# A change to a kernel

A Trainium2 kernel in raw Bass. Each change is traced through the code before it is run; then its result is given, and at the end why.

## The inputs

The reference program's inputs, by name, type and shape:

~~~text
L0_attn_x: float32 [16, 256, 128]
L0_attn_qkv_w: float32 [128, 384]
L0_attn_qkv_b: float32 [384]
L0_attn_out_w: float32 [128, 128]
L0_attn_out_b: float32 [128]
L0_attn_g_attn: float32 [128]
L0_attn_b_attn: float32 [128]
L0_attn_g1: float32 [128]
L0_attn_b1: float32 [128]
L0_attn_g2: float32 [128]
L0_attn_b2: float32 [128]
L0_attn_w_ctx: float32 [128, 128]
L0_attn_w_x: float32 [128, 128]
L0_attn_b_inl: float32 [128]
L0_attn_ff_w1: float32 [128, 512]
L0_attn_ff_b1: float32 [512]
L0_attn_ff_w2: float32 [512, 128]
L0_attn_ff_b2: float32 [128]
L0_ffn_up: float32 [8, 256, 128]
L0_ffn_gate: float32 [8, 256, 128]
L0_ffn_down: float32 [8, 128, 256]
L0_ffn_router: float32 [8, 128]
L0_ffn_w_up_s: float32 [256, 128]
L0_ffn_w_gate_s: float32 [256, 128]
L0_ffn_w_down_s: float32 [128, 256]
L0_c: float32 [16, 128]
L0_wmod: float32 [128, 768]
L1_attn_Wp: float32 [128, 40]
L1_attn_bp: float32 [40]
L1_attn_Wv: float32 [128, 128]
L1_attn_Wo: float32 [128, 128]
L1_ffn_router_w: float32 [128, 8]
L1_ffn_up_w: float32 [7, 128, 512]
L1_ffn_gate_w: float32 [7, 128, 512]
L1_ffn_down_w: float32 [7, 512, 128]
L1_ffn_shared_up_w: float32 [128, 512]
L1_ffn_shared_gate_w: float32 [128, 512]
L1_ffn_shared_down_w: float32 [512, 128]
L1_c: float32 [16, 128]
L1_wmod: float32 [128, 768]
~~~

## The kernel

This version passes the check below. Parts that the changes do not touch are left out, as marked.

~~~python
import concourse.bass as bass
from concourse import mybir
from contextlib import ExitStack
FP32 = mybir.dt.float32
BF16 = mybir.dt.bfloat16
ALU = mybir.AluOpType
ACT = mybir.ActivationFunctionType
AX_X = mybir.AxisListType.X
P = 128
BATCH, SEQ, D = 16, 256, 128
TOK = BATCH * SEQ
CH = 512
NCH = TOK // CH
BPC = CH // SEQ
# ... lines 15 to 18 left out
STEPS, DT = 8, 0.1
EPS = 1e-5
# ... lines 21 to 26 stand in the diff
    with ctx:
        def sb(name, shape, dt=FP32):
            return ctx.enter_context(nc.sbuf_tensor(name, shape, dt))
# ... lines 30 to 36 stand in the diff
        V = N
        ident = sb("ident", [P, P])
        identb = sb("identb", [P, P], BF16)
        center = sb("center", [P, P])
        meanm = sb("meanm", [P, P])
        maskqk = sb("maskqk", [P, P], BF16)
# ... lines 43 to 50 stand in the diff
        wx = sb("wx", [P, D])
        wxs = sb("wxs", [P, D])
        w1 = sb("w1", [P, FF])
        w2 = sb("w2", [P, FF // P, D])
# ... lines 55 to 62 left out
        gab = sb("gab", [P, 4, BATCH])
# ... lines 64 to 67 left out
        region = sb("region", [P, 2 * (E0 + 1) * HID0])
        va = region[:, 0:4 * HEADS0 * 64].rearrange("p (a n h c) -> p a n h c", a=2, n=2, c=64)
        va1 = region[:, 0:4 * HEADS1 * 64].rearrange("p (a n h c) -> p a n h c", a=2, n=2, c=64)
        up0 = region[:, 0:(E0 + 1) * HID0].rearrange("p (e h) -> p e h", e=E0 + 1)
        gate0 = region[:, (E0 + 1) * HID0:].rearrange("p (e h) -> p e h", e=E0 + 1)
        down0 = sb("down0", [P, E0 + 1, HID0 // P, D])
        rw0 = sb("rw0", [P, 8])
        up1 = H[:, 0:(E1 + 1) * HID1].rearrange("p (e h) -> p e h", e=E1 + 1)
        gate1 = ATT[:, 0:(E1 + 1) * HID1].rearrange("p (e h) -> p e h", e=E1 + 1)
        down1 = XS[:, 0:(E1 + 1) * HID1].rearrange("p (e j d) -> p e j d", e=E1 + 1, d=D)
        rw1 = sb("rw1", [P, 8])
        sqb = sb("sqb", [P, 4, CH])
        rsb = sb("rsb", [P, 4, CH])
        xnb = sb("xnb", [P, 4, CH])
        nb = sb("nb", [P, 2, SEQ])
        qm = sb("qm", [P, 2, 4, SEQ])
        kf = sb("kf", [P, 2, SEQ])
        mneg = sb("mneg", [P, 2, 4])
        pr = sb("pr", [P, 2, 6 * P])
# ... lines 87 to 89 left out
        lf, lw = qm[:, :, 0:2, :], qm[:, :, 2:4, :]
        zb = sb("zb", [P, 2 * HEADS1 * DEPTH])
# ... lines 92 to 103 stand in the diff
            return cols[:, n:n + 1]
        ld_x, ld_c, ld_a, ld_b, ld_m0, ld_l1, ld_m1 = [sem(f"ld_{n}") for n in ("x", "c", "a", "b", "m0", "l1", "m1")]
        credit = sem("credit")
        mod_silu, mod_ps, mod_done, mod_step = sem("mod_silu"), sem("mod_ps"), sem("mod_done"), sem("mod_step")
        ln_cen, ln_sq, ln_var, ln_lv, ln_rs, ln_xn, ln_out = [sem("ln_" + n) for n in ("cen", "sq", "var", "lv", "rs", "xn", "out")]
        a_nb, a_qkps, a_qsb, a_vps, a_va = [sem("a_" + n) for n in ("nb", "qkps", "qsb", "vps", "va")]
        a_s, a_mx, a_p, a_t, a_ptd, a_pta, a_av = [sem("a_" + n) for n in ("s", "mx", "p", "t", "ptd", "pta", "av")]
        a_ln, a_rec, a_on, a_pj, a_att, a_h = [sem("a_" + n) for n in ("ln", "rec", "on", "pj", "att", "h")]
# ... lines 112 to 122 stand in the diff
        LN_PSC, LN_PSV = 0, 4
# ... lines 124 to 133 stand in the diff
                             (meanm, a["meanm"])):
                sp.dma_start(dst[...], src).then_inc(ld_c, 16)
            for t in range(4):
                s = slice(t * TOK // 4, (t + 1) * TOK // 4)
                sp.dma_start(X[:, s], a["xT"][:, s]).then_inc(ld_x, 16)
            for dst, src in ((wqkv, a["wqkv"]), (wout, a["wout"]), (vb, a["vb"]), (qmask, a["qmask"]),
                             (ident, a["ident"]), (identb, a["identb"]), (maskqk, a["maskqk"])):
                sp.dma_start(dst[...], src).then_inc(ld_a, 16)
# ... lines 142 to 163 stand in the diff
        def _(pe):
            def ln(call, src):
                with pe.Fori(0, 2) as i:
                    for pair in range(2):
# ... lines 168 to 172 left out
                        for k in (2 * pair, 2 * pair + 1):
                            t = 8 * call + i * 4 + k
                            pe.wait_ge(ln_sq, t + 1)
# ... lines 176 to 181 stand in the diff
                for m in range(6):
                    c = (l * 6 + m) * BATCH
                    last = nc.tensor.matmul(PS[:, 7, c:c + BATCH], wmod[:, l, m * D:(m + 1) * D], sc[:, l, :],
# ... lines 185 to 189 left out
            pe.wait_ge(ln_out, LNO + 8)
            ln(LN_ATTN, H)
            pe.wait_ge(ln_out, LNO + 16)
# ... lines 193 to 304 left out
            pe.wait_ge(ln_out, LNO + 32)
            with pe.Fori(0, NCH // 2) as i:
                for k in range(2):
# ... lines 308 to 313 left out
                    for j in range(FF // P):
                        pe.wait_ge(f_g, t * 4 + j + 5)
                        last = nc.tensor.matmul(PS[:, 4 + k, :], w2[:, j, :], sqb[:, j, :],
# ... lines 317 to 373 stand in the diff
            def project_zv(b, par):
                pe.wait_ge(b_nb, b + 1)
                if not (type(b) is int and b == 0):
# ... lines 377 to 461 left out
            pe.wait_ge(ln_out, LNO + 56)
            pe.wait_ge(ld_m1, 64)
            moe(MOE[1])
        @block.scalar
        def _(act):
# ... lines 467 to 473 stand in the diff
                with act.Fori(0, 2) as i:
                    for pair in range(2):
                        for k in (2 * pair, 2 * pair + 1):
                            t = 8 * call + i * 4 + k
                            act.wait_ge(ln_cen, t + 1)
                            nc.scalar.activation(sqb[:, k, :], PS[:, LN_PSC + k, :], ACT.Square).then_inc(ln_sq, 1)
# ... lines 480 to 536 left out
            with act.Fori(0, STEPS) as n:
                for c in range(NCH):
# ... lines 539 to 541 left out
                    nc.scalar.activation(sqb[:, c % 4, :], PS[:, c, :], ACT.Tanh, bias=col(C_INL)).then_inc(i_u, 1)
            ln(LN_G2)
            with act.Fori(0, NCH // 2) as i:
                for k in range(2):
                    t = i * 2 + k
                    for j in range(FF // P):
                        act.wait_ge(f_h, t * 4 + j + 1)
                        if j == 0:
# ... lines 550 to 566 stand in the diff
            def exp_z(b):
                act.wait_ge(b_z, b + 1)
                nc.scalar.activation(ez[:, :], zb[:, :], ACT.Exp, scale=-1.0).then_inc(b_ez, 1)
            def copy_sums(b, par):
                act.wait_ge(b_w, b + 1)
                nc.scalar.activation(lw[:, par, :, :].rearrange("p g t -> p (g t)"), PS[:, 5, :], ACT.Copy).then_inc(b_lw, 1)
            def exps1(U, u):
# ... lines 574 to 576 left out
                nc.scalar.activation(pT[:, ub, 4:6, :].rearrange("p n q -> p (n q)"), PS[:, s + 1, 0:SEQ], ACT.Exp,
                                     scale=1.0 / DEPTH).then_inc(b_p, 1)
# ... lines 579 to 606 left out
        def _(dve):
            nc.vector.sem_inc(ln_xn, 4)
            nc.vector.sem_inc(ln_out, LNO)
            nc.vector.sem_inc(i_v, 4)
# ... lines 611 to 620 stand in the diff
            dve.wait_ge(mod_step, 1)
            for l in range(2):
                for n, m in ((0, 2), (1, 5)):
                    nc.vector.tensor_scalar(gsg[:, 2 * l + n, :], mod[:, l, m, :], 0.0, 2.0, ALU.is_ge, ALU.mult)
# ... lines 625 to 631 left out
            nc.vector.tensor_scalar(gsg[:, :, :], gsg[:, :, :], -1.0, None, ALU.add).then_inc(mod_step, 1)
# ... lines 633 to 635 left out
            def ln(call, dst, scale, shift):
# ... lines 637 to 730 left out
            dve.wait_ge(i_h, 1)
            ln(LN_G2, N, col(C_G2), col(C_B2))
            with dve.Fori(0, NCH // 2) as i:
                for k in range(2):
                    t = i * 2 + k
                    dve.wait_ge(f_y, t + 2)
                    nc.vector.scalar_tensor_tensor(out=H[:, bass.ds(t * CH, CH)], in0=PS[:, 4 + k, :], scalar=col(C_FB2),
                                                   in1=H[:, bass.ds(t * CH, CH)], op0=ALU.add, op1=ALU.add).then_inc(f_hy, 1)
                    dve.wait_ge(f_hy, t + 3)
                    for b in range(BPC):
                        c = t * BPC + b
                        last = nc.vector.scalar_tensor_tensor(
                            out=X[:, bass.ds(c * SEQ, SEQ)], in0=H[:, bass.ds(c * SEQ, SEQ)], scalar=gab[:, 0, bass.ds(c, 1)],
# ... lines 744 to 811 stand in the diff
                dve.wait_ge(b_zv, b + 1)
                nc.vector.tensor_tensor(zb[:, :], PS[:, 4, 0:80], bp[:, :, :].rearrange("p n z -> p (n z)"), ALU.add).then_inc(b_z, 1)
# ... lines 814 to 818 left out
            def leaves(b):
                dve.wait_ge(b_ez, b + 1)
                L = b * 6
                nc.vector.tensor_scalar(ez[:, :], ez[:, :], 1.0, None, ALU.add).then_inc(b_st, 1)
# ... lines 823 to 877 left out
        def _(pool):
# ... lines 879 to 904 left out
            pool.wait_ge(ln_out, LNO + 24)
            with pool.Fori(0, STEPS) as n:
                for c in range(NCH):
# ... lines 908 to 910 left out
                    pool.wait_ge(i_v, t + 1)
# ... lines 912 to 930 stand in the diff
            stage1(1, 1)
            with pool.Fori(0, BATCH // 2 - 1) as i:
# ... lines 933 to 935 left out
def kernel(**inputs):
# ... lines 937 to 943 left out
    arr = {}
# ... lines 945 to 967 left out
    up = np.concatenate([g["L0_ffn_up"], g["L0_ffn_w_up_s"][None]], 0)
    gate = np.concatenate([g["L0_ffn_gate"], g["L0_ffn_w_gate_s"][None]], 0)
    down = np.concatenate([g["L0_ffn_down"], g["L0_ffn_w_down_s"][None]], 0)
# ... lines 971 to 974 left out
    up = np.concatenate([g["L1_ffn_up_w"], g["L1_ffn_shared_up_w"][None]], 0)
    gate = np.concatenate([g["L1_ffn_gate_w"], g["L1_ffn_shared_gate_w"][None]], 0)
    down = np.concatenate([g["L1_ffn_down_w"], g["L1_ffn_shared_down_w"][None]], 0)
# ... lines 978 to 981 left out
    arr["wp"] = g["L1_attn_Wp"]
    arr["bp"] = np.broadcast_to(g["L1_attn_bp"], (P, 2, HEADS1 * DEPTH))
    arr["wv1"] = g["L1_attn_Wv"]
# ... lines 985 to 992 stand in the diff
        arrays[n + "_dram"] = v
        args[n] = nc.dram_tensor(n + "_dram", v.shape, mybir.dt.from_np(v.dtype), kind="ExternalInput").ap()
    args["out"] = nc.dram_tensor("out_dram", (D, TOK), FP32, kind="ExternalOutput").ap()
# ... lines 996 to 998 left out
~~~

## The check

Each version is built for the chip and then run in the instruction-level simulator with its race detector on. The run must end, and the outputs must be finite and agree with the reference within bounds. A version can fail by a data race, a semaphore race, a deadlock, NaN or inf, wrong values, a read of memory that it has not written, or a refusal by the build. The simulator fills memory that was never written with NaN and refuses most reads of bytes that still belong to an earlier tile.

## Change 1, to the kernel above

~~~diff
--- before.py
+++ after.py
@@ -21,6 +21,9 @@
 E0, HID0 = 8, 256
 E1, HID1, R1 = 7, 512, 8
 ALPHA = 2.0
+TILES = TOK // P
+SLOTS = TILES + 7
+ROW = D + 2
 SQ = P // 32
 def adaln_kernel(nc, a):
     ctx = ExitStack()
@@ -30,7 +33,7 @@
         def sem(name):
             return ctx.enter_context(nc.semaphore(name))
         X = sb("X", [P, TOK])
-        H = sb("H", [P, TOK])
+        H = sb("H", [P, TILES * ROW])
         N = sb("N", [P, TOK])
         ATT = sb("ATT", [P, TOK])
         XS = sb("XS", [P, TOK])
@@ -43,8 +46,13 @@
         maskkq = sb("maskkq", [P, P], BF16)
         qmask = sb("qmask", [P, 4])
         prefix = sb("prefix", [P, P])
-        sel = sb("sel", [8, 8 * P])
-        rank = sb("rank", [P, 4 * 8])
+        before = sb("before", [P, P])
+        ones = sb("ones", [P, P])
+        rank = sb("rank", [P, 8])
+        upto = sb("upto", [P, 8, 8])
+        tile_starts = sb("tile_starts", [P, 40])
+        tile_ids = sb("tile_ids", [P, 40])
+        token_ids = sb("token_ids", [P, TILES], mybir.dt.int32)
         wqkv = sb("wqkv", [P, 3 * D])
         wout = sb("wout", [P, D])
         wctx = sb("wctx", [P, D])
@@ -92,12 +100,21 @@
         ez = sb("ez", [P, 2 * HEADS1 * DEPTH])
         pq = sb("pq", [P, 2 * HEADS1, DEPTH, 2])
         levels = [None, None] + [sb(f"level{d}", [P, 2 * HEADS1, 2 ** d]) for d in range(2, DEPTH + 1)]
-        ncb = xnb[:, 0, :]
-        lsb = sb("lsb", [P, 4, 8])
-        cand = sb("cand", [P, 4, 8])
-        rtop = sb("rtop", [P, 3, 4])
-        ohw = sb("ohw", [P, 4, 8])
-        ohT = sb("ohT", [8, CH])
+        def table(x, n):
+            return x[:, n * 256:(n + 1) * 256].rearrange("p (t e) -> p t e", e=8)
+        qm_flat = qm[:, :, :, :].rearrange("p a g t -> p (a g t)")
+        pr_flat = pr[:, :, :].rearrange("p a t -> p (a t)")
+        lgt, less, expl, cand, onehot, cnt_a, cnt_b = [table(qm_flat, n) for n in range(7)]
+        steps8 = pr_flat[:, 0:320]
+        place = table(pr_flat, 2)
+        small = sb("small", [P, 8, 40])
+        pos = sb("pos", [P, TILES], mybir.dt.int32)
+        eid = sb("eid", [P, 40], mybir.dt.int32)
+        slot_in = sb("slot_in", [P, 4, ROW])
+        slot_out = nb[:, :, :].rearrange("p a (b d) -> p (a b) d", d=D)
+        rows = [H[:, :].rearrange("p (t c) -> p t c", c=ROW), region[:, 0:TILES * ROW].rearrange("p (t c) -> p t c", c=ROW)]
+        sorted_rows = [nc.dram_tensor(f"sorted_rows{l}", (SLOTS * P, ROW), FP32) for l in range(2)]
+        token_rows = [nc.dram_tensor(f"token_rows{l}", (TOK + SLOTS * P, D), FP32) for l in range(2)]
         PS = ctx.enter_context(nc.psum_tensor("PS", [P, 8, CH], FP32))
         C_QB, C_KB, C_OUTB, C_GA, C_BA, C_G1, C_B1, C_G2, C_B2, C_INL, C_FB2 = range(11)
         def col(n):
@@ -112,11 +129,17 @@
         i_p, i_u, i_d, i_v, i_x, i_h, i_z, i_w = [sem("i_" + n) for n in ("p", "u", "d", "v", "x", "h", "z", "w")]
         f_h, f_g, f_y, f_hy, f_x = [sem("f_" + n) for n in ("h", "g", "y", "hy", "x")]
         b_nb, b_zv, b_z, b_va, b_ez, b_lv, b_lt, b_lf, b_w, b_lw, b_st = [
-            sem("b_" + n) for n in ("nb", "zv", "z", "va", "ez", "lv", "lt", "lf", "w", "lw", "st")]
+            sem("b_" + n) for n in ("nb", "zv", "z", "va", "ez", "lv", "logits", "lf", "w", "lw", "st")]
         b_s, b_p, b_av, b_ln, b_rec, b_on, b_pj, b_x = [
             sem("b_" + n) for n in ("s", "p", "av", "ln", "rec", "on", "pj", "x")]
-        m_nc, m_lg, m_st, m_ex, m_oh, m_ohT, m_ohs, m_bc, m_xm, m_u, m_sg, m_hm, m_dn, m_x = [
-            sem("m_" + n) for n in ("nc", "lg", "st", "ex", "oh", "ohT", "ohs", "bc", "xm", "u", "sg", "hm", "dn", "x")]
+        RS = [{n: sem(f"r{l}_{n}") for n in (
+            "staged", "xt", "xt_sb", "logits", "logits_sb", "exp", "onehot", "counts", "step", "pos",
+            "fill", "dispatched", "s_up", "s_silu", "s_hidden", "s_sum", "s_x",
+            "xk", "xf", "up", "silu", "hidden", "ht", "hf", "down", "y", "back", "x")} for l in range(2)]
+        for l in range(2):
+            RS[l]["load"] = [sem(f"r{l}_load{n}") for n in range(4)]
+            RS[l]["sent"] = [sem(f"r{l}_sent{n}") for n in range(4)]
+            RS[l]["rows"] = [sem(f"r{l}_rows{n}") for n in range(2)]
         st_out = sem("st_out")
         va_ones = sem("va_ones")
         block = ctx.enter_context(nc.Block())
@@ -124,10 +147,10 @@
         A_PST, A_PSO, A_PSM = 4, 6, 7
         LN_MODA0, LN_ATTN, LN_G1, LN_G2, LN_MODB0, LN_MODA1, LN_MODB1 = range(7)
         LNO = 4
-        J0, J1 = (E0 + 1) * (HID0 // P), (E1 + 1) * (HID1 // P)
-        MOE = [dict(l=0, E=E0, NH=HID0 // P, up=up0, gate=gate0, down=down0, rw=rw0, J=J0, j0=0, e0=0, ln=LN_MODB0),
-               dict(l=1, E=E1, NH=HID1 // P, up=up1, gate=gate1, down=down1, rw=rw1, J=J1, j0=NCH * J0, e0=NCH * E0,
-                    ln=LN_MODB1)]
+        LD_M0 = 11 * 16
+        MOE = [dict(l=0, E=E0, NH=HID0 // P, HID=HID0, up=up0, gate=gate0, down=down0, rw=rw0, cap=E0 - 1, ln=LN_MODB0),
+               dict(l=1, E=E1, NH=HID1 // P, HID=HID1, up=up1, gate=gate1, down=down1, rw=rw1, cap=E1 - 1, ln=LN_MODB1)]
+        LOADS = [(SLOTS - r + 3) // 4 for r in range(4)]
         @block.sync
         def _(sp):
             for dst, src in ((cT, a["cT"]), (wmod, a["wmod"]), (cols, a["cols"]), (center, a["center"]),
@@ -142,22 +165,56 @@
             for dst, src in ((wctx, a["wctx"]), (wx, a["wx"]), (w1, a["w1"]), (w2, a["w2"]), (b1c, a["b1c"])):
                 sp.dma_start(dst[...], src).then_inc(ld_b, 16)
             for dst, src in ((down0, a["down0"]), (rw0, a["rw0"]),
-                             (sel, a["sel"]), (rank, a["rank"])):
+                             (rank, a["rank"]), (before, a["before"]), (ones, a["ones"]), (upto, a["upto"]),
+                             (tile_starts, a["tile_starts"]), (tile_ids, a["tile_ids"]), (token_ids, a["token_ids"])):
                 sp.dma_start(dst[...], src).then_inc(ld_m0, 16)
             for dst, src in ((wp, a["wp"]), (bp, a["bp"]), (wv1, a["wv1"]), (wo1, a["wo1"]), (prefix, a["prefix"]),
                              (maskkq, a["maskkq"])):
                 sp.dma_start(dst[...], src).then_inc(ld_l1, 16)
             sp.dma_start(rw1[:, :], a["rw1"]).then_inc(ld_m1, 16)
+            for l in range(2):
+                sp.dma_start(sorted_rows[l][:, :], a["empty_rows"]).then_inc(RS[l]["fill"], 16)
             sp.wait_ge(a_av, 8 * BATCH)
             for dst, src in ((up0, a["up0"]), (gate0, a["gate0"])):
                 sp.dma_start(dst, src).then_inc(ld_m0, 16)
             sp.wait_ge(i_h, 1)
             for dst, src in ((gate1, a["gate1"]), (down1, a["down1"])):
                 sp.dma_start(dst, src).then_inc(ld_m1, 16)
-            sp.wait_ge(f_x, NCH)
+            def tiles(l):
+                q = RS[l]
+                sp.wait_ge(q["dispatched"], 16 * TILES)
+                def load(i, off):
+                    k, r = i * 4 + off, off % 4
+                    if off >= 4:
+                        sp.wait_ge(q["xk"], k - 3)
+                        sp.wait_ge(q["y"], k - 3)
+                        sp.wait_ge(q["sent"][r], (i + off // 4) * 16)
+                    sp.dma_start(slot_in[:, r, :], sorted_rows[l][bass.ds(k * P, P), :]).then_inc(q["load"][r], 16)
+                for k in range(4):
+                    load(0, k)
+                with sp.Fori(0, (SLOTS - 4) // 4) as i:
+                    for u in range(4):
+                        load(i, 4 + u)
+                for k in range(4 + (SLOTS - 4) // 4 * 4, SLOTS):
+                    load(0, k)
+            def returned(l):
+                q = RS[l]
+                for r in range(4):
+                    sp.wait_ge(q["sent"][r], 16 * LOADS[r])
+                with sp.Fori(0, NCH // 2) as i:
+                    for k in range(2):
+                        t = i * 2 + k
+                        sp.wait_ge(q["back"], t + 1)
+                        sp.dma_start(sqb[:, k, :].rearrange("p (n d) -> p n d", d=D),
+                                     token_rows[l][bass.ds(t * CH, CH), :].rearrange("(n p) d -> p n d", p=P)
+                                     ).then_inc(q["rows"][k], 16)
+            tiles(0)
             sp.dma_start(up1, a["up1"]).then_inc(ld_m1, 16)
+            returned(0)
+            tiles(1)
+            returned(1)
             with sp.Fori(0, NCH) as t:
-                sp.wait_ge(m_x, NCH + t + 2)
+                sp.wait_ge(RS[1]["x"], t + 3)
                 sp.dma_start(a["out"][:, bass.ds(t * CH, CH)], X[:, bass.ds(t * CH, CH)]).then_inc(st_out, 16)
             sp.wait_ge(st_out, 16 * NCH)
         @block.tensor
@@ -176,6 +233,9 @@
                             pe.wait_ge(ln_lv, t + 1)
                             nc.tensor.matmul(PS[:, LN_PSV + k % 2, :], meanm[:, :], sqb[:, k, :],
                                              start=True, stop=True).then_inc(ln_var, 1)
+            for l in range(2):
+                for n in ("xt", "back"):
+                    nc.tensor.sem_inc(RS[l][n], 2)
             pe.wait_ge(ld_c, 80)
             pe.wait_ge(mod_silu, 1)
             for l in range(2):
@@ -317,57 +377,126 @@
                                                 start=(j == 0), stop=(j == FF // P - 1))
                     last.then_inc(f_y, 1)
             def moe(c):
-                E, NH, J, l = c["E"], c["NH"], c["J"], c["l"]
-                up, gate, down = c["up"], c["gate"], c["down"]
-                with pe.Fori(0, NCH) as t:
-                    T = t + NCH * l
-                    pe.wait_ge(m_nc, T + 1)
-                    pe.wait_ge(m_ohs, T + 1)
-                    for n in range(4):
-                        last = nc.tensor.matmul(PS[:, 7, n * 8:(n + 1) * 8], ncb[:, n * P:(n + 1) * P], c["rw"][:, :],
-                                                start=True, stop=True)
-                    last.then_inc(m_lg, 1)
-                    def broadcast(e):
-                        q = c["e0"] + t * E + e
-                        if e == 0:
-                            pe.wait_ge(m_oh, T + 1)
-                            for n in range(4):
-                                last = nc.tensor.transpose(PS[0:8, 7, n * P:(n + 1) * P], ohw[:, n, :], ident[:, :])
-                            last.then_inc(m_ohT, 1)
-                            pe.wait_ge(m_ohs, T + 2)
-                        pe.wait_ge(m_xm, q + 1)
-                        nc.tensor.matmul(PS[:, 5 + e % 2, :], sel[:, e * P:(e + 1) * P], ohT[:, :],
-                                         start=True, stop=True).then_inc(m_bc, 1)
-                    def sum_down(j):
-                        pe.wait_ge(m_hm, c["j0"] + t * J + j + 3)
-                        e, hb = order[j]
-                        m = nc.tensor.matmul(PS[:, 4, :], down[:, e, hb, :], rsb[:, j % 2, :],
-                                             start=(j == 0), stop=(j == J - 1))
-                        if j == J - 1:
-                            m.then_inc(m_dn, 1)
-                    order = [(E, hb) for hb in range(NH)] + [(e, hb) for e in range(E) for hb in range(NH)]
-                    for j, (e, hb) in enumerate(order):
-                        jj = c["j0"] + t * J + j
-                        if e < E and hb == 0:
-                            pe.wait_ge(m_xm, c["e0"] + t * E + e + 3)
-                        pe.wait_ge(m_sg, jj + 1)
-                        nc.tensor.matmul(PS[:, j % 2, :], gate[:, e, hb * P:(hb + 1) * P], ncb, start=True, stop=True)
-                        pe.wait_ge(m_hm, jj + 1)
-                        nc.tensor.matmul(PS[:, 2 + j % 2, :], up[:, e, hb * P:(hb + 1) * P],
-                                         ncb if e == E else xnb[:, 1 + e % 2, :], start=True, stop=True).then_inc(m_u, 1)
-                        if e == E and hb == NH - 1:
-                            broadcast(0)
-                        if e < E and hb == 0 and e + 1 < E:
-                            broadcast(e + 1)
-                        if j:
-                            sum_down(j - 1)
-                    sum_down(J - 1)
+                E, NH, HID, l = c["E"], c["NH"], c["HID"], c["l"]
+                up, gate, down, q = c["up"], c["gate"], c["down"], RS[c["l"]]
+                up_f = up.rearrange("p e h -> p (e h)")
+                gate_f = gate.rearrange("p e h -> p (e h)")
+                down_f = (down[:, :, :, :] if l == 0 else down).rearrange("p e j d -> p (e j d)")
+                with pe.Fori(0, NCH // 2) as i:
+                    for k in range(2):
+                        t = i * 2 + k
+                        x = xnb[:, k, :]
+                        pe.wait_ge(q["staged"], t + 1)
+                        pe.wait_ge(q["logits_sb"], t + 1)
+                        for n in range(4):
+                            last = nc.tensor.matmul(PS[:, 4 + k, n * 8:(n + 1) * 8], x[:, n * P:(n + 1) * P],
+                                                    c["rw"][:, :], start=True, stop=True)
+                        last.then_inc(q["logits"], 1)
+                        pe.wait_ge(q["xt_sb"], t + 1)
+                        for n in range(4):
+                            last = nc.tensor.transpose(PS[:, 2 + k, n * P:(n + 1) * P], x[:, n * P:(n + 1) * P], ident[:, :])
+                        last.then_inc(q["xt"], 1)
+                pe.wait_ge(q["onehot"], 1)
+                oh = onehot.rearrange("p t e -> p (t e)")
+                nc.tensor.matmul(PS[:, 6, 0:256], before[:, :], oh, start=True, stop=True)
+                nc.tensor.matmul(PS[:, 7, 0:256], ones[:, :], oh, start=True, stop=True).then_inc(q["counts"], 1)
+                def shared_down(t, hb):
+                    j = t * NH + hb
+                    pe.wait_ge(q["s_hidden"], j + 3)
+                    if hb == 0 and not (type(t) is int and t == 0):
+                        pe.wait_ge(q["s_x"], t)
+                    m = nc.tensor.matmul(PS[:, 4, :], down[:, E, hb, :], rsb[:, hb % 2, :], start=(hb == 0), stop=(hb == NH - 1))
+                    if hb == NH - 1:
+                        m.then_inc(q["s_sum"], 1)
+                def shared(t, first):
+                    x = N[:, bass.ds(t * CH, CH)]
+                    for hb in range(NH):
+                        j = t * NH + hb
+                        pe.wait_ge(q["s_silu"], j + 1)
+                        nc.tensor.matmul(PS[:, hb % 2, :], gate[:, E, hb * P:(hb + 1) * P], x, start=True, stop=True)
+                        pe.wait_ge(q["s_hidden"], j + 1)
+                        nc.tensor.matmul(PS[:, 2 + hb % 2, :], up[:, E, hb * P:(hb + 1) * P], x,
+                                         start=True, stop=True).then_inc(q["s_up"], 1)
+                        if hb:
+                            shared_down(t, hb - 1)
+                        elif not first:
+                            shared_down(t - 1, NH - 1)
+                pe.wait_ge(q["xt_sb"], NCH + 2)
+                pe.wait_ge(q["logits_sb"], NCH + 2)
+                shared(0, True)
+                with pe.Fori(1, NCH) as t:
+                    shared(t, False)
+                shared_down(NCH - 1, NH - 1)
+                def expert(k):
+                    return pe.value_load(eid[0:1, bass.ds(k, 1)], min_val=0, max_val=c["cap"])
+                def turn(i, off):
+                    k, r = i * 4 + off, off % 4
+                    pe.wait_ge(q["load"][r], (i + off // 4 + 1) * 16)
+                    if off:
+                        pe.wait_ge(q["xf"], k)
+                    nc.tensor.transpose(PS[:, 7, 0:P], slot_in[:, r, 0:D], ident[:, :]).then_inc(q["xk"], 1)
+                def gate_up(i, off):
+                    k, b = i * 4 + off, off % 2
+                    e = expert(k)
+                    pe.wait_ge(q["xf"], k + 1)
+                    if off >= 2:
+                        pe.wait_ge(q["silu"], k - 1)
+                    nc.tensor.matmul(PS[:, b, 0:HID], xnb[:, b, 0:P], gate_f[:, bass.ds(e * HID, HID)], start=True, stop=True)
+                    if off >= 2:
+                        pe.wait_ge(q["hidden"], k - 1)
+                    nc.tensor.matmul(PS[:, 2 + b, 0:HID], xnb[:, b, 0:P], up_f[:, bass.ds(e * HID, HID)],
+                                     start=True, stop=True).then_inc(q["up"], 1)
+                def turn_hidden(i, off):
+                    k, b = i * 4 + off, off % 2
+                    pe.wait_ge(q["hidden"], k + 1)
+                    if off >= 2:
+                        pe.wait_ge(q["hf"], k - 1)
+                    for n in range(NH):
+                        last = nc.tensor.transpose(PS[:, 4 + b, n * P:(n + 1) * P], rsb[:, b, n * P:(n + 1) * P], ident[:, :])
+                    last.then_inc(q["ht"], 1)
+                def sum_down(i, off):
+                    k, b = i * 4 + off, off % 2
+                    e = expert(k)
+                    pe.wait_ge(q["hf"], k + 1)
+                    if off >= 1:
+                        pe.wait_ge(q["y"], k)
+                    for n in range(NH):
+                        last = nc.tensor.matmul(PS[:, 6, 0:D], rsb[:, 2 + b, n * P:(n + 1) * P],
+                                                down_f[:, bass.ds(e * (NH * D) + n * D, D)], start=(n == 0), stop=(n == NH - 1))
+                    last.then_inc(q["down"], 1)
+                def slot(i, off):
+                    if off < SLOTS:
+                        gate_up(i, off)
+                    if 1 <= off <= SLOTS:
+                        turn_hidden(i, off - 1)
+                    if off >= 2:
+                        sum_down(i, off - 2)
+                    if off < SLOTS - 1:
+                        turn(i, off + 1)
+                pe.wait_ge(q["pos"], 1)
+                pe.wait_ge(q["s_x"], NCH)
+                turn(0, 0)
+                for k in range(3):
+                    slot(0, k)
+                with pe.Fori(0, (SLOTS - 3) // 4 - 1) as i:
+                    for u in range(4):
+                        slot(i, 3 + u)
+                for k in range(SLOTS - 4, SLOTS + 2):
+                    slot(0, k)
+                with pe.Fori(0, NCH // 2) as i:
+                    for k in range(2):
+                        t = i * 2 + k
+                        pe.wait_ge(q["rows"][k], i * 16 + 16)
+                        pe.wait_ge(q["x"], t + 1)
+                        for n in range(4):
+                            last = nc.tensor.transpose(PS[:, k, n * P:(n + 1) * P], sqb[:, k, n * P:(n + 1) * P], ident[:, :])
+                        last.then_inc(q["back"], 1)
             pe.wait_ge(f_x, NCH)
             ln(LN_MODB0, X)
             pe.wait_ge(ln_out, LNO + 40)
-            pe.wait_ge(ld_m0, 96)
+            pe.wait_ge(ld_m0, LD_M0)
             moe(MOE[0])
-            pe.wait_ge(m_x, NCH + 1)
+            pe.wait_ge(RS[0]["x"], NCH + 2)
             ln(LN_MODA1, X)
             pe.wait_ge(ln_out, LNO + 48)
             pe.wait_ge(ld_l1, 96)
@@ -467,7 +596,9 @@
             nc.scalar.sem_inc(ln_lv, 2)
             nc.scalar.sem_inc(f_g, 4)
             nc.scalar.sem_inc(credit, 1)
-            nc.scalar.sem_inc(m_sg, 2)
+            for l in range(2):
+                nc.scalar.sem_inc(RS[l]["xt_sb"], 2)
+                nc.scalar.sem_inc(RS[l]["s_silu"], 2)
             act.wait_ge(ld_c, 80)
             nc.scalar.activation(sc[:, :, :], cT[:, :, :], ACT.Silu).then_inc(mod_silu, 1)
             def ln(call):
@@ -550,17 +681,58 @@
                             act.wait_ge(f_y, t + 1)
                         nc.scalar.activation(sqb[:, j, :], PS[:, j, :], ACT.Gelu, bias=b1c[:, j:j + 1]).then_inc(f_g, 1)
             def moe(c):
-                J, l = c["J"], c["l"]
-                with act.Fori(0, NCH) as t:
-                    T = t + NCH * l
-                    for j in range(J):
-                        jj = c["j0"] + t * J + j
-                        if l and j == 0:
-                            act.wait_ge(m_st, 4 * NCH + 5 * t + 2)
-                            nc.scalar.activation(cand[:, :, :], lsb[:, :, :], ACT.Exp).then_inc(m_ex, 1)
-                        act.wait_ge(m_u, jj + 1)
-                        act.wait_ge(m_hm, jj + 1)
-                        nc.scalar.activation(sqb[:, j % 2, :], PS[:, j % 2, :], ACT.Silu).then_inc(m_sg, 1)
+                NH, HID, l, q = c["NH"], c["HID"], c["l"], RS[c["l"]]
+                act.wait_ge(ln_out, LNO + 8 * c["ln"] + 8)
+                with act.Fori(0, NCH // 2) as i:
+                    for k in range(2):
+                        t = i * 2 + k
+                        act.wait_ge(q["xt"], t + 3)
+                        nc.scalar.activation(rows[l][:, bass.ds(t * 4, 4), 0:D], PS[:, 2 + k, :].rearrange("p (n d) -> p n d", d=D),
+                                             ACT.Copy).then_inc(q["xt_sb"], 1)
+                if l:
+                    act.wait_ge(q["step"], 2)
+                    nc.scalar.activation(expl, less, ACT.Exp).then_inc(q["exp"], 1)
+                def shared(t):
+                    for hb in range(NH):
+                        j = t * NH + hb
+                        act.wait_ge(q["s_up"], j + 1)
+                        act.wait_ge(q["s_hidden"], j + 1)
+                        nc.scalar.activation(sqb[:, hb % 2, :], PS[:, hb % 2, :], ACT.Silu).then_inc(q["s_silu"], 1)
+                with act.Fori(0, NCH // 4) as i:
+                    for k in range(4):
+                        shared(i * 4 + k)
+                def copy_x(i, off):
+                    k, b = i * 4 + off, off % 2
+                    act.wait_ge(q["xk"], k + 1)
+                    nc.scalar.activation(xnb[:, b, 0:P], PS[:, 7, 0:P], ACT.Copy).then_inc(q["xf"], 1)
+                def silu(i, off):
+                    k, b = i * 4 + off, off % 2
+                    act.wait_ge(q["up"], k + 1)
+                    if off >= 2:
+                        act.wait_ge(q["hidden"], k - 1)
+                    nc.scalar.activation(sqb[:, b, 0:HID], PS[:, b, 0:HID], ACT.Silu).then_inc(q["silu"], 1)
+                def weight(i, off):
+                    k, r = i * 4 + off, off % 4
+                    act.wait_ge(q["down"], k + 1)
+                    if off:
+                        act.wait_ge(q["sent"][r], (i + off // 4) * 16)
+                    nc.scalar.activation(slot_out[:, r, :], PS[:, 6, 0:D], ACT.Copy,
+                                         scale=slot_in[:, r, D + 1:D + 2]).then_inc(q["y"], 1)
+                def slot(i, off):
+                    if off < SLOTS:
+                        silu(i, off)
+                    if off >= 2:
+                        weight(i, off - 2)
+                    if off < SLOTS - 1:
+                        copy_x(i, off + 1)
+                copy_x(0, 0)
+                for k in range(3):
+                    slot(0, k)
+                with act.Fori(0, (SLOTS - 3) // 4 - 1) as i:
+                    for u in range(4):
+                        slot(i, 3 + u)
+                for k in range(SLOTS - 4, SLOTS + 2):
+                    slot(0, k)
             ln(LN_MODB0)
             moe(MOE[0])
             ln(LN_MODA1)
@@ -611,10 +783,9 @@
             nc.vector.sem_inc(f_hy, 2)
             nc.vector.sem_inc(f_y, 1)
             nc.vector.sem_inc(i_x, NCH)
-            nc.vector.sem_inc(m_hm, 2)
-            nc.vector.sem_inc(m_xm, 2)
-            nc.vector.sem_inc(m_x, 1)
-            nc.vector.sem_inc(m_ohs, 1)
+            for l in range(2):
+                for n in ("logits_sb", "s_hidden", "x"):
+                    nc.vector.sem_inc(RS[l][n], 2)
             nc.vector.sem_inc(credit, 1)
             dve.wait_ge(mod_ps, 1)
             nc.vector.tensor_copy(mod[:, :, :, :].rearrange("p l m b -> p (l m b)"), PS[:, 7, 0:12 * BATCH]).then_inc(mod_step, 1)
@@ -744,68 +915,132 @@
                             in1=X[:, bass.ds(c * SEQ, SEQ)], op0=ALU.mult, op1=ALU.add)
                     last.then_inc(f_x, 1)
             def moe(c):
-                E, J, l = c["E"], c["J"], c["l"]
-                with dve.Fori(0, NCH) as t:
-                    T = t + NCH * l
-                    def item(j):
-                        jj = c["j0"] + t * J + j
-                        dve.wait_ge(m_sg, jj + 3)
-                        nc.vector.tensor_tensor(rsb[:, j % 2, :], sqb[:, j % 2, :], PS[:, 2 + j % 2, :],
-                                                ALU.mult).then_inc(m_hm, 1)
-                    def masked(e):
-                        dve.wait_ge(m_bc, c["e0"] + t * E + e + 1)
-                        nc.vector.tensor_tensor(xnb[:, 1 + e % 2, :], ncb, PS[:, 5 + e % 2, :], ALU.mult).then_inc(m_xm, 1)
-                    S = 4 * t if l == 0 else 4 * NCH + 5 * t
-                    dve.wait_ge(m_lg, T + 1)
-                    lg = PS[:, 7, 0:32].rearrange("p (n e) -> p n e", n=4)
-                    def wide(x):
-                        return x.rearrange("p (n o) -> p n o", o=1).to_broadcast([P, 4, 8])
-                    nc.vector.reduce_max(rtop[:, 0, :], lg, AX_X).then_inc(m_st, 1)
-                    dve.wait_ge(m_st, S + 1)
-                    nc.vector.tensor_tensor(lsb[:, :, :], lg, wide(rtop[:, 0, :]), ALU.subtract).then_inc(m_st, 1)
-                    dve.wait_ge(m_st, S + 2)
-                    if l:
-                        dve.wait_ge(m_ex, t + 1)
-                        nc.vector.reduce_sum(rtop[:, 1, :], cand[:, :, :], AX_X)
-                    nc.vector.scalar_tensor_tensor(out=ohw[:, :, :], in0=lsb[:, :, :], scalar=0.0,
-                                                   in1=rank[:, :].rearrange("p (n e) -> p n e", n=4),
-                                                   op0=ALU.is_equal, op1=ALU.mult).then_inc(m_st, 1)
-                    dve.wait_ge(m_st, S + 3)
-                    last = nc.vector.reduce_max(rtop[:, 0, :], ohw[:, :, :], AX_X)
-                    if l:
-                        last = nc.vector.reciprocal(rtop[:, 2, :], rtop[:, 1, :])
-                    last.then_inc(m_st, 1)
-                    dve.wait_ge(m_st, S + 4)
-                    nc.vector.tensor_tensor(ohw[:, :, :], ohw[:, :, :], wide(rtop[:, 0, :]),
-                                            ALU.is_equal).then_inc(m_st if l else m_oh, 1)
-                    if l:
-                        dve.wait_ge(m_st, S + 5)
-                        nc.vector.scalar_tensor_tensor(out=ohw[:, :, :], in0=ohw[:, :, :], scalar=ALPHA,
-                                                       in1=wide(rtop[:, 2, :]), op0=ALU.mult, op1=ALU.mult).then_inc(m_oh, 1)
-                    NH = c["NH"]
-                    for j in range(NH - 1):
-                        item(j)
-                    dve.wait_ge(m_ohT, T + 1)
-                    nc.vector.tensor_copy(ohT[:, :], PS[0:8, 7, :]).then_inc(m_ohs, 1)
-                    masked(0)
-                    item(NH - 1)
-                    for e in range(E):
-                        for hb in range(NH):
-                            item(NH + e * NH + hb)
-                            if hb == 0 and e + 1 < E:
-                                masked(e + 1)
-                    dve.wait_ge(m_dn, T + 1)
+                E, NH, HID, l, q = c["E"], c["NH"], c["HID"], c["l"], RS[c["l"]]
+                with dve.Fori(0, NCH // 2) as i:
+                    for k in range(2):
+                        t = i * 2 + k
+                        dve.wait_ge(q["logits"], t + 1)
+                        nc.vector.tensor_copy(lgt[:, bass.ds(t * 4, 4), :],
+                                              PS[:, 4 + k, 0:32].rearrange("p (n e) -> p n e", n=4)).then_inc(q["logits_sb"], 1)
+                dve.wait_ge(q["logits_sb"], NCH + 2)
+                done = [0]
+                def link(ins):
+                    done[0] += 1
+                    ins.then_inc(q["step"], 1)
+                    dve.wait_ge(q["step"], done[0])
+                def over(x, shape):
+                    return x.to_broadcast(shape)
+                def last_axis(x):
+                    return x.rearrange("p (n o) -> p n o", o=1)
+                T8 = [P, TILES, 8]
+                top, total, invert, weight, place_f = [small[:, n, 0:TILES] for n in range(5)]
+                link(nc.vector.reduce_max(top, lgt, AX_X))
+                link(nc.vector.tensor_tensor(less, lgt, over(last_axis(top), T8), ALU.subtract))
+                link(nc.vector.tensor_scalar(cand, less, 0.0, None, ALU.is_equal))
+                link(nc.vector.tensor_tensor(cand, cand, over(rank[:, :].rearrange("p (o e) -> p o e", o=1), T8), ALU.mult))
+                link(nc.vector.reduce_max(top, cand, AX_X))
+                nc.vector.tensor_tensor(onehot, cand, over(last_axis(top), T8), ALU.is_equal).then_inc(q["onehot"], 1)
+                dve.wait_ge(q["onehot"], 1)
+                if l:
+                    dve.wait_ge(q["exp"], 1)
+                    link(nc.vector.reduce_sum(total, expl, AX_X))
+                    link(nc.vector.reciprocal(invert, total))
+                    link(nc.vector.tensor_scalar(weight, onehot[:, :, 7], -ALPHA, ALPHA, ALU.mult, ALU.add))
+                    dve.wait_ge(q["xt_sb"], NCH + 2)
+                    link(nc.vector.tensor_tensor(rows[l][:, :, D + 1], weight, invert, ALU.mult))
+                else:
+                    dve.wait_ge(q["xt_sb"], NCH + 2)
+                    link(nc.vector.memset(rows[l][:, :, D + 1], 1.0))
+                link(nc.vector.tensor_copy(rows[l][:, :, D].bitcast(mybir.dt.int32), token_ids[:, :]))
+                dve.wait_ge(q["counts"], 1)
+                cnt = PS[:, 7, 0:256].rearrange("p (t e) -> p t e", e=8)
+                cum = PS[:, 6, 0:256].rearrange("p (t e) -> p t e", e=8)
+                link(nc.vector.tensor_copy(cnt_a, cnt))
+                src, dst = cnt_a, cnt_b
+                for n in (1, 2, 4, 8, 16):
+                    nc.vector.tensor_copy(dst[:, 0:n, :], src[:, 0:n, :])
+                    link(nc.vector.tensor_tensor(dst[:, n:, :], src[:, n:, :], src[:, 0:TILES - n, :], ALU.add))
+                    src, dst = dst, src
+                per = src[:, TILES - 1, :]
+                tiles, ends, base = [small[:, n, 0:8] for n in (5, 6, 7)]
+                gt = steps8.rearrange("p (e m) -> p e m", e=8)
+                link(nc.vector.tensor_tensor(gt, over(last_axis(per), [P, 8, 40]),
+                                             over(tile_starts[:, :].rearrange("p (o m) -> p o m", o=1), [P, 8, 40]), ALU.is_gt))
+                link(nc.vector.reduce_sum(tiles, gt, AX_X))
+                g8 = steps8[:, 0:64].rearrange("p (e f) -> p e f", e=8)
+                link(nc.vector.tensor_tensor(g8, upto[:, :, :], over(tiles.rearrange("p (o f) -> p o f", o=1), [P, 8, 8]), ALU.mult))
+                link(nc.vector.reduce_sum(ends, g8, AX_X))
+                link(nc.vector.tensor_tensor(base, ends, tiles, ALU.subtract))
+                link(nc.vector.tensor_scalar(base, base, float(P), None, ALU.mult))
+                link(nc.vector.tensor_tensor(place, src, cum, ALU.add))
+                link(nc.vector.tensor_tensor(place, place, cnt, ALU.subtract))
+                link(nc.vector.tensor_tensor(place, place, over(base.rearrange("p (o f) -> p o f", o=1), T8), ALU.add))
+                link(nc.vector.tensor_tensor(place, place, onehot, ALU.mult))
+                link(nc.vector.reduce_sum(place_f, place, AX_X))
+                link(nc.vector.tensor_copy(pos[:, :], place_f))
+                ge = steps8.rearrange("p (m e) -> p m e", e=8)
+                link(nc.vector.tensor_tensor(ge, over(last_axis(tile_ids[:, :]), [P, 40, 8]),
+                                             over(ends.rearrange("p (o f) -> p o f", o=1), [P, 40, 8]), ALU.is_ge))
+                link(nc.vector.reduce_sum(small[:, 0, :], ge, AX_X))
+                nc.vector.tensor_scalar(eid[:, :], small[:, 0, :], float(c["cap"]), None, ALU.min).then_inc(q["pos"], 1)
+                def hidden(t, hb):
+                    j = t * NH + hb
+                    dve.wait_ge(q["s_silu"], j + 3)
+                    nc.vector.tensor_tensor(rsb[:, hb % 2, :], sqb[:, hb % 2, :], PS[:, 2 + hb % 2, :],
+                                            ALU.mult).then_inc(q["s_hidden"], 1)
+                def gated(t, ps):
                     for b in range(BPC):
-                        q = t * BPC + b
+                        n = t * BPC + b
                         last = nc.vector.scalar_tensor_tensor(
-                            out=X[:, bass.ds(q * SEQ, SEQ)], in0=PS[:, 4, b * SEQ:(b + 1) * SEQ],
-                            scalar=gab[:, 2 * l + 1, bass.ds(q, 1)], in1=X[:, bass.ds(q * SEQ, SEQ)],
+                            out=X[:, bass.ds(n * SEQ, SEQ)], in0=ps[:, b * SEQ:(b + 1) * SEQ],
+                            scalar=gab[:, 2 * l + 1, bass.ds(n, 1)], in1=X[:, bass.ds(n * SEQ, SEQ)],
                             op0=ALU.mult, op1=ALU.add)
-                    last.then_inc(m_x, 1)
+                    return last
+                def add_shared(t):
+                    dve.wait_ge(q["s_sum"], t + 1)
+                    gated(t, PS[:, 4, :]).then_inc(q["s_x"], 1)
+                for hb in range(NH):
+                    hidden(0, hb)
+                with dve.Fori(1, NCH) as t:
+                    hidden(t, 0)
+                    add_shared(t - 1)
+                    for hb in range(1, NH):
+                        hidden(t, hb)
+                add_shared(NCH - 1)
+                def gate_hidden(i, off):
+                    k, b = i * 4 + off, off % 2
+                    dve.wait_ge(q["silu"], k + 1)
+                    if off >= 2:
+                        dve.wait_ge(q["ht"], k - 1)
+                    nc.vector.tensor_tensor(rsb[:, b, 0:HID], sqb[:, b, 0:HID], PS[:, 2 + b, 0:HID],
+                                            ALU.mult).then_inc(q["hidden"], 1)
+                def copy_hidden(i, off):
+                    k, b = i * 4 + off, off % 2
+                    dve.wait_ge(q["ht"], k + 1)
+                    if off >= 2:
+                        dve.wait_ge(q["down"], k - 1)
+                    nc.vector.tensor_copy(rsb[:, 2 + b, 0:HID], PS[:, 4 + b, 0:HID]).then_inc(q["hf"], 1)
+                def slot(i, off):
+                    if off < SLOTS:
+                        gate_hidden(i, off)
+                    if 1 <= off <= SLOTS:
+                        copy_hidden(i, off - 1)
+                for k in range(3):
+                    slot(0, k)
+                with dve.Fori(0, (SLOTS - 3) // 4 - 1) as i:
+                    for u in range(4):
+                        slot(i, 3 + u)
+                for k in range(SLOTS - 4, SLOTS + 2):
+                    slot(0, k)
+                with dve.Fori(0, NCH // 2) as i:
+                    for k in range(2):
+                        t = i * 2 + k
+                        dve.wait_ge(q["back"], t + 3)
+                        gated(t, PS[:, k, :]).then_inc(q["x"], 1)
             ln(LN_MODB0, N, mod[:, 0, 4, :], mod[:, 0, 3, :])
-            dve.wait_ge(ld_m0, 96)
+            dve.wait_ge(ld_m0, LD_M0)
             moe(MOE[0])
-            dve.wait_ge(m_x, NCH + 1)
+            dve.wait_ge(RS[0]["x"], NCH + 2)
             ln(LN_MODA1, N, mod[:, 1, 1, :], mod[:, 1, 0, :])
             dve.wait_ge(ld_l1, 96)
             def values1(b, par):
@@ -912,19 +1147,34 @@
                     nc.gpsimd.tensor_tensor(rsb[:, c % 4, :], sqb[:, c % 4, :], XS[:, c * CH:(c + 1) * CH],
                                             ALU.subtract).then_inc(i_d, 1)
             pool.wait_ge(i_x, NCH + STEPS * NCH)
-            nc.gpsimd.tensor_tensor(H[:, :], H[:, :], XS[:, :], ALU.add).then_inc(i_h, 1)
+            nc.gpsimd.tensor_tensor(H[:, 0:TOK], H[:, 0:TOK], XS[:, :], ALU.add).then_inc(i_h, 1)
             def moe(c):
-                J, l = c["J"], c["l"]
+                l, q = c["l"], RS[c["l"]]
                 pool.wait_ge(ln_out, LNO + 8 * c["ln"] + 8)
-                with pool.Fori(0, NCH) as t:
-                    pool.wait_ge(m_x, t + NCH * l + 1)
-                    nc.gpsimd.tensor_copy(ncb, N[:, bass.ds(t * CH, CH)]).then_inc(m_nc, 1)
+                with pool.Fori(0, NCH // 2) as i:
+                    for k in range(2):
+                        t = i * 2 + k
+                        pool.wait_ge(q["xt"], t + 1)
+                        nc.gpsimd.tensor_copy(xnb[:, k, :], N[:, bass.ds(t * CH, CH)]).then_inc(q["staged"], 1)
+                pool.wait_ge(q["pos"], 1)
+                pool.wait_ge(q["fill"], 16)
+                for n in range(TILES):
+                    nc.gpsimd.indirect_dma_start(sorted_rows[l][:, :], bass.IndirectOffsetOnAxis(pos[:, n:n + 1], 0),
+                                                 rows[l][:, n, :], None).then_inc(q["dispatched"], 16)
+                def send(k):
+                    r = k % 4
+                    pool.wait_ge(q["y"], k + 1)
+                    nc.gpsimd.indirect_dma_start(
+                        token_rows[l][:, :], bass.IndirectOffsetOnAxis(slot_in[:, r, D:D + 1].bitcast(mybir.dt.int32), 0),
+                        slot_out[:, r, :], None).then_inc(q["sent"][r], 16)
+                for k in range(SLOTS):
+                    send(k)
             moe(MOE[0])
             def stage1(b, par):
                 if not (type(b) is int and b < 2):
                     pool.wait_ge(b_zv, b - 1)
                 nc.gpsimd.tensor_copy(nb[:, par, :], N[:, bass.ds(b * SEQ, SEQ)]).then_inc(b_nb, 1)
-            pool.wait_ge(m_x, NCH + 1)
+            pool.wait_ge(RS[0]["x"], NCH + 2)
             clear_values(va1, 5, HD1)
             pool.wait_ge(ln_out, LNO + 48)
             stage1(0, 0)
@@ -985,8 +1235,16 @@
     arr["wo1"] = g["L1_attn_Wo"]
     x = np.arange(LEAVES)[:, None] ^ np.arange(LEAVES)[None, :]
     arr["prefix"] = np.kron(np.eye(SQ), np.sum([x < 2 ** n for n in range(DEPTH)], 0)).astype(f)
-    arr["sel"] = np.kron(np.eye(8), np.ones((1, P))).astype(f)
-    arr["rank"] = np.broadcast_to(np.tile(8.0 - np.arange(8), 4), (P, 32)).astype(f)
+    arr["rank"] = np.broadcast_to(8.0 - np.arange(8), (P, 8)).astype(f)
+    arr["before"] = np.triu(np.ones((P, P), f), 1)
+    arr["ones"] = np.ones((P, P), f)
+    arr["upto"] = np.broadcast_to(np.tril(np.ones((8, 8), f)), (P, 8, 8))
+    arr["tile_starts"] = np.broadcast_to(np.arange(40) * P, (P, 40)).astype(f)
+    arr["tile_ids"] = np.broadcast_to(np.arange(40), (P, 40)).astype(f)
+    arr["token_ids"] = (np.arange(TILES)[None, :] * P + np.arange(P)[:, None]).astype(np.int32)
+    empty = np.zeros((SLOTS * P, ROW), f)
+    empty.view(np.int32)[:, D] = TOK + np.arange(SLOTS * P)
+    arr["empty_rows"] = empty
     arrays, args = {}, {}
     for n, v in arr.items():
         v = np.ascontiguousarray(v)
~~~

### Trace

**1. The diff in order.**
- Constants: TILES=32, SLOTS=39, ROW=130. H goes to [P,4160].
- `sel`, `lsb`, `cand`, `rtop`, `ohw`, `ohT` go. `before`, `ones`, `upto`, `tile_starts`, `tile_ids`, `token_ids`, `small`, `pos`, `eid`, `slot_in` arrive.
- Tables overlay `qm` and `pr`, `slot_out` overlays `nb`, `rows` overlay H and `region`. DRAM scratch: `sorted_rows`, `token_rows`.
- Semaphores: 14 `m_*` replaced by `RS`.
- sync: nine early `ld_m0` loads, fill, `tiles`, `returned`. `f_x` wait dropped.
- PE, ACT, DVE, Pool: `moe` rewritten. Host arrays changed.

**2. Space and shapes.** Added per partition: 256+512+512+32+256+160+160+128+1280+128+160+2080 = 5664 B. Removed: 4096+128+128+128+48+128+2048 = 6704 B. The total shrinks. `qm` holds 2048 floats against 7*256=1792. `pr` holds 1536, and `place` ends at 768. `region` holds 4608 against 4160. `nb` is 512 floats = 4*128. Semaphores: 28*2+10*2 = 76 new, 71 kept and printed, 147 in all.

**3. Load counts.** Nine early plus `up0`, `gate0` = 11, and `LD_M0 = 11 * 16`. `ld_m1`: rw1, gate1, down1, up1 = 64, matching the PE wait. Does `up1` overwrite live `rows[0]` in H? The load follows `tiles(0)`, which opens with `sp.wait_ge(q["dispatched"], 16 * TILES)`, so all 32 scatters out of H have ended. That wait also covers the dropped `f_x`.

**4. Staging loop.** `xt` starts at 2. Pool at t=0,1 passes; t=2 needs 3, the transposes of t=0, and PE's logits matmuls on the same `xnb[:, 0, :]` came earlier; matmuls complete in program order. PE at t=2 needs `xt_sb` 3 (ACT read bank 2) and `logits_sb` 3 (DVE read bank 4). At t=7, ACT needs 10 = 2+8. `rows[0]` in H: ACT first waits for `ln_out` LNO+40, after DVE's last read of H. Closed.

**5. Routing arithmetic.** Ties are broken by `rank`, so `onehot` has one 1. `before` is strictly upper, so `cum` counts earlier partitions of the tile. The scan runs 1,2,4,8,16; five swaps leave `src = cnt_b`, inclusive over tiles; `place = src + cum - cnt + base` is the exclusive position. `gt` sums to ceil(count/128); the eight sums total at most 32+7=39 = SLOTS. `ends` is inclusive and `base = (ends - tiles)*128`. `ge` counts the experts whose end is at or below the slot; the cap is 7 or 6. Layer 1's expert 7 runs with expert 6's weights, but `weight` is `-ALPHA*1+ALPHA = 0`. The other rows get ALPHA/sum, as the removed code gave. Values below 2^24 convert exactly to int32.

**6. DVE dependences.** The Trainium skill's VectorE page warns that a same-engine read after write needs a semaphore. Each dependent step goes through `link`, which waits on its own count. The one unlinked instruction, `tensor_copy(dst[:, 0:n, :]...)`, is followed by a linked instruction on the FIFO engine, and nothing reads its output before that wait. In layer 1 ACT waits `step` 2, when `less` exists, and DVE waits `exp`. `small[:, 0, :]` reuses `top` after its last reader. Each instruction has at most one PSUM input.

**7. Banks for counts.** PE writes banks 6 and 7 after `onehot`; DVE reads them after `counts`. PE then uses only 0 to 4 until `pe.wait_ge(q["pos"], 1)`, so the long DVE chain cannot collide with `turn` in bank 7.

**8. Shared expert.** NH is 2 or 4, so parity of hb equals parity of j. PE at j needs `s_silu` j+1, that is silu j-2 done, and likewise for hidden. Does DVE overwrite `rsb[:, hb % 2, :]` before `shared_down(j-2)` reads it? hidden(j) follows up(j), and PE issues down(j-2) before gate(j); closed by in-order matmuls. At t=1, PE issues down(0,NH-1) before down(1,0), which waits `s_x` 1; DVE runs hidden(1,0), then `add_shared(0)` on `s_sum` 1. No cycle. t=7 ends with `shared_down(7, NH-1)` outside the loop and `s_x`=8, which PE awaits.

**9. Slot trip counts.** sync: 0-3, loop (35//4=8 trips) 4-35, tail 36-38. PE/ACT/DVE: slots 0-2, loop (36//4-1=8) 3-34, tail 35-40. Last `turn` is 38 at off 37; last `sum_down` is 38 at off 40. LOADS = 10,10,10,9, matching the lanes.

**10. Slot hazards, k=9 (lane 1).** The load waits `xk` 6, `y` 6, and `sent[1]` 32, slots 1 and 5 sent; so columns 0:D, D+1 and D of the old tile are all consumed. `turn(9)` waits `load[1]` 48 and `xf` 9. `copy_x` overwrites `xnb[:, 1, 0:P]`: gate_up(7) precedes turn(9) on PE. gate_up(9) waits `xf` 10, silu 8, hidden 8. turn_hidden(9) waits `hidden` 10, `hf` 8. DVE waits `ht` 8 before `rsb[:,1]` and `down` 8 before `rsb[:,3]`. sum_down(9) waits `y` 9 before bank 6. ACT's weight waits `sent[1]` 32 before `slot_out[:,1]`. Each lane has one DMA in flight per semaphore, so partial increments of two transfers cannot mix, as the Trainium skill's DMA page requires.

**11. Is there a cycle?** PE slot k needs copy_x(k) from ACT slot k-1, which follows weight(k-3), which needs sum_down(k-3) from PE slot k-1. sum_down(k-2) needs weight(k-3) and DVE's copy_hidden(k-2) from DVE slot k-1. turn(k+1) needs load k+1, hence send k-3, hence `y` from ACT slot k-1. Every edge points to an earlier slot or an earlier part of the same slot. Closed.

**12. DRAM.** The scatters wait for `fill` 16 and `pos`. Positions are distinct within and across the 32 DMAs, so unordered scatters touch different rows. Padding rows carry ids TOK+row, inside the TOK+4992 rows of `token_rows`, with zero data and zero weight. Each token id occurs once, so rows 0..4095 are all written before `returned` passes its four `sent` waits. Whether the detector takes the true rows of a scatter or its whole range is not shown by any printed line.

**13. Return.** `back` starts at 2: the DMA at t=2 needs 3, so `sqb[:, 0, :]` was transposed. PE needs `x` t+1, DVE `back` t+3, sync's output `x` t+3 = 2+t+1. Row p of block n is token t*512+n*128+p, matching `token_ids`. Layer 1's `stage1` rewrites `nb` after `x` ≥ NCH+2, which follows all sends.

**14. Operand forms.** `value_load` indices are bounded by `cap`; expert slices end at 9*256 or 8*512 at most. Copy with a [P,1] `scale` is a form the Trainium skill's ScalarE pages allow. Register demand of the many `value_load` calls cannot be totalled from the printed lines.

**15. Weighing.** No fault was met. The riskiest new access is the reload of `slot_in[:, r, :]` under three consumers, closed by the `xk`, `y` and `sent[r]` waits. What remains is builder register limits and the treatment of scatters. The forecast is a pass.

Verdict before the run: it passes the check (chance of passing: 75 in 100).

### Result

The version passed the check.

## Why change 1 passed

A near version failed with a data race:

~~~text
RaceCondition: Single-core race (core 0)
WRITE(token_rows0) without proper synchronization with prior op WRITE(token_rows0) that updates r0_sent1 to 144, but this WRITE only waited on r0_sent1 >= 128. Both are SDMA packets (numbered per (queue, engine) ring, over the whole run, in the order their producers registered them): prior is packet #65 on SWDGE queue 0 (qPoolDynamic) engine 2; current is packet #66 on SWDGE queue 0 (qPoolDynamic) engine 2: same ring (engine 2), but no packet from #65 up to (not including) #66 carries DMB or WB, and a bit on the later packet itself orders nothing before it. Remedy: DMB or WB on the earlier pac [cut]
[cut]
~~~

From that version to this one (the hunks that bear on the fault; 9 others are left out):

~~~diff
--- before.py
+++ after.py
@@ -116,5 +115,5 @@
         rows = [H[:, :].rearrange("p (t c) -> p t c", c=ROW), region[:, 0:TILES * ROW].rearrange("p (t c) -> p t c", c=ROW)]
         sorted_rows = [nc.dram_tensor(f"sorted_rows{l}", (SLOTS * P, ROW), FP32) for l in range(2)]
-        token_rows = [nc.dram_tensor(f"token_rows{l}", (TOK + P, D), FP32) for l in range(2)]
+        token_rows = [nc.dram_tensor(f"token_rows{l}", (TOK + SLOTS * P, D), FP32) for l in range(2)]
         PS = ctx.enter_context(nc.psum_tensor("PS", [P, 8, CH], FP32))
         C_QB, C_KB, C_OUTB, C_GA, C_BA, C_G1, C_B1, C_G2, C_B2, C_INL, C_FB2 = range(11)
@@ -175,9 +173,6 @@
                 sp.dma_start(dst[...], src).then_inc(ld_l1, 16)
             sp.dma_start(rw1[:, :], a["rw1"]).then_inc(ld_m1, 16)
-            sp.wait_ge(ld_m0, 10 * 16)
             for l in range(2):
-                sp.dma_start(sorted_rows[l][:, :].rearrange("(k p) c -> p k c", p=P),
-                             empty_row[:, :].rearrange("p (k c) -> p k c", k=1).to_broadcast([P, SLOTS, ROW])
-                             ).then_inc(RS[l]["fill"], 16)
+                sp.dma_start(sorted_rows[l][:, :], a["empty_rows"]).then_inc(RS[l]["fill"], 16)
             sp.wait_ge(a_av, 8 * BATCH)
             for dst, src in ((up0, a["up0"]), (gate0, a["gate0"])):
@@ -1256,7 +1243,7 @@
     arr["tile_ids"] = np.broadcast_to(np.arange(40), (P, 40)).astype(f)
     arr["token_ids"] = (np.arange(TILES)[None, :] * P + np.arange(P)[:, None]).astype(np.int32)
-    empty = np.zeros((P, ROW), f)
-    empty.view(np.int32)[:, D] = TOK + np.arange(P)
-    arr["empty_row"] = empty
+    empty = np.zeros((SLOTS * P, ROW), f)
+    empty.view(np.int32)[:, D] = TOK + np.arange(SLOTS * P)
+    arr["empty_rows"] = empty
     arrays, args = {}, {}
     for n, v in arr.items():
~~~

The place most likely to break is the Pool scatter into `token_rows`. Consecutive sends are in flight together. Send k waits only for `y` k+1. The waits behind it reach no later than send k-2: `weight` of slot k waits for send k-4, and it follows `silu` of slot k+2, whose load waited for send k-2. Nothing waits for send k-1. So slot 34's send knows `r0_sent1` >= 128 (from slot 33's `weight`), while slot 33's own send raises it to 144. Those are the message's two numbers; that the current write is slot 34's is likely, since the message does not name it.

Unordered sends are safe only if their destination rows differ. Here `empty.view(np.int32)[:, D] = TOK + np.arange(SLOTS * P)` gives each of the 4992 padded rows its own id, and `token_rows` has `TOK + SLOTS * P` rows. Real tokens occur once each.

In the near version one `empty_row` was broadcast to all 39 slots with ids `TOK + np.arange(P)`. A padding row at partition p in any slot wrote row TOK+p, so two sends hit the same rows. The message supplies the rule for a write after a write: same ring, no DMB or WB on the earlier packet, no order. The Trainium skill's DMA page agrees that DMAs on one engine and queue are not ordered. Those dump rows are never read back, since `returned` loads rows 0 to 4095.

On a chip. No chip run of this version is shown, and a pass in the simulator leaves that open.

The trace in hindsight. The deciding step is 12: it has the ids `TOK+row` and the 4992 extra rows, but never says that overlapping sends need distinct padding ids. Step 15 then names the `slot_in` reload as riskiest instead.

Step 6 is false in "The one unlinked instruction": the `onehot` write and the `eid` write are not linked either. The first is closed by `dve.wait_ge(q["onehot"], 1)`, the second is handed over by `pos`.

The pass settles the doubts of steps 12 and 14 for the simulator and builder: the scatters were accepted with these ids, and the registers sufficed.

To carry over. When a change adds indirect scatters that may be in flight together, check that every destination index, padding rows included, is distinct across those DMAs as well as within one; a shared dump row is a write-write race even on one queue.
